# A change to a kernel

A Trainium2 kernel in raw Bass. Each change is traced through the code before it is run; then its result is given, and at the end why.

## The kernel

This version passes the check below. Parts that the changes do not touch are left out, as marked.

~~~python
import concourse.bass as bass
from concourse import mybir
from contextlib import ExitStack
F32 = mybir.dt.float32
F16 = mybir.dt.float16
I32 = mybir.dt.int32
U32 = mybir.dt.uint32
ALU = mybir.AluOpType
ACT = mybir.ActivationFunctionType
X = mybir.AxisListType.X
P = 128
N = 6250
D = 256
# ... lines 14 to 19 stand in the diff
PER_IT = 2 * HALF
# ... lines 21 to 31 stand in the diff
HC = H // P
CAP = NT * P + P
ROW = D + 4
NODE_CHAIN = 33
M_CHAIN = 2
SLOT_TILES = 2 * (-(-(2 * N // P + NEXP) // 2))
WSCALE = 64.0
def program(nc, x, src, dst, edge_weight, gnn_W1, gnn_b1, gnn_W2, gnn_b2, Wqkv, Wout, gamma,
            Wr, br, ln_g, ln_b, ffn_W1, ffn_b1, ffn_W2, ffn_b2, out):
    xn_table = nc.dram_tensor("xn_table", (N, D), F32, kind="Internal").ap()
    slots = nc.dram_tensor("slots", (NEXP * CAP + P, ROW), F32, kind="Internal").ap()
    with ExitStack() as ctx:
        base = ctx.enter_context(nc.sbuf_tensor("base", [P, NEXP], F32))
        pid = ctx.enter_context(nc.sbuf_tensor("pid", [P, 1], F32))
        ident = ctx.enter_context(nc.sbuf_tensor("ident", [P, P], F32))
        padrow = ctx.enter_context(nc.sbuf_tensor("padrow", [P, ROW], F32))
        banks = [ctx.enter_context(nc.psum_tensor(f"bank{i}", [P, 512], F32)) for i in range(8)]
        with ExitStack() as part:
            nodes_and_edges(nc, part, banks, base, pid, ident, padrow, xn_table, slots, x, src, dst, edge_weight,
                            gnn_W1, gnn_b1, gnn_W2, gnn_b2, Wqkv, Wout, gamma, Wr, br, out)
        with ExitStack() as part:
            experts(nc, part, banks, base, pid, ident, padrow, slots, ln_g, ln_b, ffn_W1, ffn_b1, ffn_W2, ffn_b2, out)
class Chain:
    def __init__(self, eng, sem, start=0):
        self.eng, self.sem, self.start, self.n = eng, sem, start, 0
    def did(self, ins):
        ins.then_inc(self.sem, 1)
        self.n += 1
    def __call__(self, ins):
        self.did(ins)
        self.eng.wait_ge(self.sem, self.start + self.n)
def nodes_and_edges(nc, part, banks, base, pid, ident, padrow, xn_table, slots, x, src, dst, edge_weight,
                    gnn_W1, gnn_b1, gnn_W2, gnn_b2, Wqkv, Wout, gamma, Wr, br, out):
    def sb(name, shape, dt=F32):
        return part.enter_context(nc.sbuf_tensor(name, shape, dt))
    def sem(name):
        return part.enter_context(nc.semaphore(name))
    acc_flat = sb("acc", [P, KC * ACCN])
    acc = acc_flat[:, :].rearrange("p (c n) -> p c n", c=KC)
    xall = acc_flat[:, 0:NT * D].rearrange("p (t d) -> p t d", d=D)
    st6 = sb("st6", [P, NT, 6])
    mean = sb("mean", [P, NT])
    rstd = sb("rstd", [P, NT])
    tmp49 = sb("tmp49", [P, NT])
# ... lines 76 to 79 left out
    kmax = sb("kmax", [P, KC])
    e_raw = sb("e_raw", [P, EB, P], I32)
    s_raw = sb("s_raw", [P, EB, P], I32)
    e_blk = sb("e_blk", [P, EB, P])
# ... lines 84 to 98 stand in the diff
    hot = [sb(f"hot{h}", [P, HALF, W]) for h in range(2)]
    gidx = sb("gidx", [P, 1], I32)
    gdw = sb("gdw", [P, 2])
    ghot = sb("ghot", [P, P])
    iota = sb("iota", [P, P])
# ... lines 104 to 158 left out
    slot = sb("slot", [P, 2], I32)
    tok = sb("tok", [P, 1])
    psE = [banks[0], banks[1]]
    psT = banks[2]
# ... lines 163 to 165 left out
    s_x = [sem(f"s_xload{g}") for g in range(7)]
    s_w = sem("s_w")
    s_e = sem("s_e")
    s_gp = sem("s_gp")
# ... lines 170 to 175 stand in the diff
    s_stored = sem("s_stored")
    s_xsTp = sem("s_xsTp")
    s_xsT = sem("s_xsT")
    s_kT = sem("s_kT")
    s_km = sem("s_km")
    s_wt = sem("s_wt")
    s_wtc = sem("s_wtc")
    s_nk = sem("s_nk")
# ... lines 184 to 189 stand in the diff
    s_table = sem("s_table")
    s_idx = sem("s_idx")
    s_got = [[sem(f"s_got{h}_{k}") for k in range(HALF)] for h in range(2)]
    s_mult = sem("s_mult")
    s_added = sem("s_added")
    s_ch = sem("s_ch")
# ... lines 196 to 237 left out
    NW = 14
    NCONST = 8
    def rows_of(t):
        return LAST if isinstance(t, int) and t == FULL else P
# ... lines 242 to 247 stand in the diff
        for g in range(6):
            sp.dma_start(xall[:, 8 * g:8 * g + 8, :],
                         x[8 * g * P:8 * (g + 1) * P, :].rearrange("(t p) d -> p t d", p=P)).then_inc(s_x[g], 16)
        sp.wait_ge(s_const, 3)
        sp.dma_start(xall[0:LAST, FULL, :], x[FULL * P:N, :]).then_inc(s_x[6], 16)
        with sp.Fori(0, 6) as g:
            for h in range(2):
                sp.wait_ge(s_xs, 2 * g + h + 1)
                sp.dma_start(xn_table[bass.ds((2 * g + h) * 4 * P, 4 * P), :].rearrange("(t p) d -> p t d", p=P),
# ... lines 257 to 260 left out
        sp.dma_start(xn_table[FULL * P:N, :], xs[0:LAST, 0, 0, :]).then_inc(s_tab[0], 16)
        sp.wait_ge(s_tab[0], 16 * 7)
        sp.dma_start(out[N:N + P, :], zeros[:, 0:D]).then_inc(s_out, 16)
        sp.sem_inc(s_table, 1)
        def context_load(t, c):
            rows = rows_of(t)
            sp.wait_ge(s_cT, t + 1)
            sp.dma_start(xin[0:rows, c % 2, :], xn_table[bass.ds(t * P, rows), :]).then_inc(s_cl[c % 2], 16)
        def node_load(t):
            rows = rows_of(t)
            sp.wait_ge(s_nT, t + 1)
            sp.dma_start(xn_in[0:rows, :], xn_table[bass.ds(t * P, rows), :]).then_inc(s_nl, 16)
            sp.wait_ge(s_x2free, t + 1)
            sp.dma_start(x_in[0:rows, :], x[bass.ds(t * P, rows), :]).then_inc(s_nlx, 16)
        def node_store(t):
            rows = rows_of(t)
            sp.wait_ge(s_x2, t + 1)
            sp.dma_start(out[bass.ds(t * P, rows), :], x2[0:rows, :]).then_inc(s_out, 16)
        with sp.Fori(0, CTX_IT) as i:
            for c in range(CTX):
                context_load(i * CTX + c, c)
        context_load(FULL, 0)
        with sp.Fori(0, FULL) as t:
            node_load(t)
            node_store(t)
        node_load(FULL)
        node_store(FULL)
        sp.wait_ge(s_out, 16 * NT + 16)
    @block.gpsimd
    def _(pool):
        def diagonal(buf, op, fill, pattern, mult, base_=0):
            return pool.affine_select(out=buf, in_=buf, compare_op=op, fill=fill, base=base_, pattern=pattern,
                                      channel_multiplier=mult)
        pool.memset(ident[:, :], 0.0).then_inc(s_gp, 1)
        pool.memset(tri[:, :], 1.0).then_inc(s_gp, 1)
        pool.iota(iota[:, :], pattern=[[1, P]], base=0, channel_multiplier=0,
                  allow_small_or_imprecise_dtypes=True).then_inc(s_gp, 1)
        pool.iota(pid[:, :], pattern=[[0, 1]], base=0, channel_multiplier=1,
                  allow_small_or_imprecise_dtypes=True).then_inc(s_gp, 1)
        pool.iota(iota8[:, :], pattern=[[1, NEXP]], base=0, channel_multiplier=0,
                  allow_small_or_imprecise_dtypes=True).then_inc(s_gp, 1)
        pool.iota(base[:, :], pattern=[[CAP, NEXP]], base=0, channel_multiplier=0,
                  allow_small_or_imprecise_dtypes=True).then_inc(s_gp, 1)
        pool.iota(floor_[:, :], pattern=[[P, EB]], base=0, channel_multiplier=1,
# ... lines 305 to 313 stand in the diff
            pool.dma_start(slots[NEXP * CAP + k * P // 2:NEXP * CAP + (k + 1) * P // 2, :], padrow[r, :]).then_inc(s_sc[k], 16)
        pool.wait_ge(s_flag, 1)
        pool.wait_ge(s_table, 1)
        bad = pool.value_load(flag[0:1, 0:1], min_val=0, max_val=1)
        with pool.If(bad):
            with pool.Fori(0, ET) as t:
                pool.wait_ge(s_gi, t + 1)
                pool.sem_inc(s_hold, 1)
                pool.indirect_dma_start(out=got[0][:, 0, :], out_offset=None, in_=xn_table[:, :],
                                        in_offset=bass.IndirectOffsetOnAxis(ap=gidx[:, 0:1], axis=0)).then_inc(s_gg, 16)
        def gathers(i, h):
            pool.wait_ge(s_idx, 2 * i + h + 1)
            pool.sem_inc(s_hold, 1)
            for k in range(HALF):
                pool.indirect_dma_start(out=got[h][:, k, :], out_offset=None, in_=xn_table[:, :],
                                        in_offset=bass.IndirectOffsetOnAxis(ap=idx[h][:, k:k + 1], axis=0)
                                        ).then_inc(s_got[h][k], 16)
        def scatters(t):
            rows = rows_of(t)
            pool.wait_ge(s_slot, t + 2)
            pool.sem_inc(s_hold, 1)
# ... lines 335 to 360 stand in the diff
        act.dma_start(wraw[:, 0, :, :], two(gnn_W1)).then_inc(s_w, 16)
        act.dma_start(wraw[:, 1, :, :], two(gnn_W2)).then_inc(s_w, 16)
        act.dma_start(wout[:, :, :], two(Wout)).then_inc(s_w, 16)
        act.dma_start(wr[:, :, :], two(Wr)).then_inc(s_w, 16)
# ... lines 365 to 370 left out
        def group_copy(g, h):
            act.wait_ge(s_xsTp, g + 3)
            act.wait_ge(s_kT, g + 1)
            for c in range(KC):
                last = act.activation(xsT[:, h, c, :], banks[c][:, :], ACT.Copy)
            last.then_inc(s_xsT, 1)
        with act.Fori(0, 6) as g:
# ... lines 378 to 381 left out
        for c in range(KC):
            last = act.activation(xsT[:, 0, c, 0:P], banks[c][:, 0:P], ACT.Copy)
        last.then_inc(s_xsT, 1)
        for m, wt in enumerate((w1T, w2T)):
            act.wait_ge(s_wt, m + 1)
            act.activation(wt[:, :, :].rearrange("p c n -> p (c n)"), banks[4 + m][:, :], ACT.Copy).then_inc(s_wtc, 1)
        def context(t, c):
# ... lines 389 to 392 left out
            act.activation(xT[:, h, :, 0:rows], psTc[h][:, 0:256].rearrange("p (c n) -> p c n", c=KC)[:, :, 0:rows],
                           ACT.Copy).then_inc(s_cx, 1)
        def context_exp(t, c):
# ... lines 396 to 400 left out
            act.activation(v[0:rows, h, :], psKV[h][0:rows, D:2 * D], ACT.Copy).then_inc(s_cek, 1)
# ... lines 402 to 408 left out
        context_exp(FULL, 0)
        def node(t):
            rows = rows_of(t)
            act.wait_ge(s_nT, t + 2)
            act.activation(nT[:, :, 0:rows], psT[:, 0:256].rearrange("p (c n) -> p c n", c=KC)[:, :, 0:rows],
                           ACT.Copy).then_inc(s_nTc, 1)
# ... lines 415 to 417 left out
            act.activation(gr[0:rows, :], banks[4][0:rows, 0:D], ACT.Copy).then_inc(s_gr, 1)
# ... lines 419 to 421 left out
            act.activation(qT[:, :, 0:rows], psT[:, 256:512].rearrange("p (c n) -> p c n", c=KC)[:, :, 0:rows],
                           ACT.Copy).then_inc(s_qTc, 1)
# ... lines 424 to 430 left out
            act.activation(x2T[:, :, 0:rows], banks[7][:, 0:256].rearrange("p (c n) -> p c n", c=KC)[:, :, 0:rows],
                           ACT.Copy).then_inc(s_x2Tc, 1)
            act.wait_ge(s_d, t + 1)
            act.activation(gt[0:rows, 1:2], gt[0:rows, 0:1], ACT.Exp).then_inc(s_ed, 1)
        with act.Fori(0, FULL) as t:
            node(t)
        node(FULL)
# ... lines 438 to 443 stand in the diff
        dve.memset(negk[:, :], 0.0).then_inc(s_const, 1)
        dve.memset(padrow[:, 0:D], 0.0).then_inc(s_const, 1)
        dve.memset(padrow[:, D + 1:ROW], 0.0).then_inc(s_const, 1)
# ... lines 447 to 460 stand in the diff
        one(dve.tensor_tensor(tmp49[:, :], tmp49[:, :], tmp49[:, :], ALU.mult))
        one(dve.tensor_scalar(tmp49[:, :], tmp49[:, :], 0.25, 1e-5, op0=ALU.mult, op1=ALU.add))
        one(dve.tensor_tensor(rstd[:, :], st6[:, :, 2], st6[:, :, 5], ALU.add))
        dve.scalar_tensor_tensor(out=tmp49[:, :], in0=rstd[:, :], scalar=1.0 / D, in1=tmp49[:, :],
                                 op0=ALU.mult, op1=ALU.add).then_inc(s_var, 1)
        dve.wait_ge(s_std, 1)
        one(dve.reciprocal(rstd[:, :], rstd[:, :]))
        def normalise(t, h, k):
            return dve.tensor_scalar(xs[:, h, k, :], xall[:, bass.ds(t, 1), :].rearrange("p a d -> p (a d)"),
                                     mean[:, bass.ds(t, 1)], rstd[:, bass.ds(t, 1)], op0=ALU.subtract, op1=ALU.mult)
        def key_max(g, cols):
            dve.wait_ge(s_kT, g + 3)
            for c in range(KC):
                last = dve.reduce_max(kmaxg[:, c, bass.ds(g, 1)], banks[2 + c][:, 0:cols], axis=X)
# ... lines 475 to 482 left out
        with dve.Fori(0, 5) as g:
# ... lines 484 to 491 left out
        normalise(FULL, 0, 0).then_inc(s_xs, 1)
# ... lines 493 to 495 left out
        dve.memset(acc_flat[:, :], 0.0).then_inc(s_dve, 1)
        one.n += 1
        one(dve.reduce_max(kmax[:, :], kmaxg[:, :, :], axis=X))
        dve.tensor_scalar(kmax[:, :], kmax[:, :], -1.0, None, op0=ALU.mult).then_inc(s_nk, 1)
        dve.wait_ge(s_nkc, 1)
# ... lines 501 to 537 stand in the diff
            with dve.Fori(0, ET) as t:
                dve.tensor_scalar(gidx[:, :], srcT[:, bass.ds(t, 1)], 0.0, None, op0=ALU.add).then_inc(s_gi, 1)
                dve.tensor_scalar(gdw[:, 0:1], dabT[:, bass.ds(t, 1)], 0.0, None, op0=ALU.add)
                dve.tensor_scalar(gdw[:, 1:2], wallT[:, bass.ds(t, 1)], 0.0, None, op0=ALU.add)
                dve.memset(node0[:, :], 0.0).then_inc(s_gc, 1)
                dve.wait_ge(s_gc, t * (3 * NT + 1) + 1)
                dve.sem_inc(s_holdv, 1)
                with dve.Fori(0, NT) as n:
                    done = t * (3 * NT + 1) + 1 + n * 3
                    dve.tensor_scalar(ghot[:, :], iota[:, :], node0[:, 0:1], gdw[:, 0:1], op0=ALU.add, op1=ALU.is_equal).then_inc(s_gc, 1)
                    dve.wait_ge(s_gc, done + 1)
                    dve.tensor_scalar(ghot[:, :], ghot[:, :], gdw[:, 1:2], None, op0=ALU.mult).then_inc(s_gc, 1)
                    dve.wait_ge(s_gc, done + 2)
                    dve.sem_inc(s_gd, 1)
                    dve.tensor_scalar(node0[:, :], node0[:, :], float(P), None, op0=ALU.add)
                    dve.wait_ge(s_gm, t * NT + n + 1)
# ... lines 554 to 593 stand in the diff
            rows = rows_of(t)
            r = slice(0, rows)
            ch = Chain(dve, s_dve, CH0 + M_CHAIN + t * NODE_STEPS)
            dve.wait_ge(s_nTc, t + 1)
            dve.scalar_tensor_tensor(out=sT[:, :, 0:rows], in0=nT[:, :, 0:rows], scalar=1.0,
                                     in1=acc[:, :, bass.ds(t * P, rows)], op0=ALU.add, op1=ALU.mult).then_inc(s_sT, 1)
# ... lines 600 to 602 left out
            ch(dve.reduce_max(hd[r, 0, :], q8, axis=X))
            dve.tensor_tensor(qs8, q8, hd[r, 0, :].unsqueeze(2).to_broadcast([rows, HEADS, DH]), ALU.subtract).then_inc(s_qs, 1)
            dve.wait_ge(s_eq, t + 1)
            ch(dve.reduce_sum(hd[r, 1, :], eq8, axis=X))
            ch(dve.reciprocal(hd[r, 2, :], hd[r, 1, :]))
            dve.tensor_tensor(qn8, eq8, hd[r, 2, :].unsqueeze(2).to_broadcast([rows, HEADS, DH]), ALU.mult).then_inc(s_qn, 1)
            dve.wait_ge(s_gr, t + 1)
            dve.scalar_tensor_tensor(out=gl[r, :], in0=gr[r, :], scalar=0.2, in1=gr[r, :], op0=ALU.mult, op1=ALU.max).then_inc(s_lk, 1)
# ... lines 611 to 613 left out
            ch(dve.bn_stats(bn[r, 0, :], banks[6][r, 0:D]))
            dve.sem_inc(s_holdv, 1)
            ch(dve.bn_aggr(mv[r, 0, :], bn[r, 0, :]))
            dve.tensor_scalar(ss[r, 1:2], mv[r, 0, 1:2], 1e-5, None, op0=ALU.add).then_inc(s_v, 1)
# ... lines 618 to 620 left out
            ch.did(dve.tensor_scalar(t2[r, :], banks[6][r, 0:D], mv[r, 0, 0:1], rs[r, 1:2], op0=ALU.subtract, op1=ALU.mult))
            dve.wait_ge(s_nlx, 16 * t + 16)
            dve.scalar_tensor_tensor(out=t1[r, :], in0=gl[r, :], scalar=rs[r, 0:1], in1=x_in[r, :],
                                     op0=ALU.mult, op1=ALU.add).then_inc(s_x2free, 1)
# ... lines 625 to 628 left out
            dve.tensor_tensor(x2[r, :], t1[r, :], t3[r, :], ALU.add).then_inc(s_x2, 1)
            dve.wait_ge(s_x2, t + 1)
            for k, (a, b) in ((1, (x2, x2n)), (2, (x2n, row))):
# ... lines 632 to 634 left out
                dve.tensor_scalar(ss[r, k + 1:k + 2], mv[r, k, 1:2], 1e-5, None, op0=ALU.add).then_inc(s_v, 1)
# ... lines 636 to 650 left out
            dve.tensor_tensor(gt[r, 0:1], top[r, 1:2], top[r, 0:1], ALU.subtract).then_inc(s_d, 1)
# ... lines 652 to 655 left out
            dve.tensor_tensor(oh[r, 2, :], oh[r, 0, :], oh[r, 1, :], ALU.add).then_inc(s_both, 1)
# ... lines 657 to 674 left out
        dve.wait_ge(s_cc, NT + 2)
        one(dve.reciprocal(ksum[:, :], psC[:, D:D + KC]))
        one(dve.tensor_scalar(ksum[:, :], ksum[:, :], float(DH) ** -0.5, None, op0=ALU.mult))
        for c in range(KC):
            for b in range(P // DH):
                b_ = slice(b * DH, (b + 1) * DH)
# ... lines 681 to 683 left out
        for c in range(KC):
            last = dve.tensor_scalar(M[:, c, :], banks[6][:, c * D:(c + 1) * D], ksum[:, c:c + 1], None, op0=ALU.mult)
        last.then_inc(s_M, 1)
        assert M_CHAIN == one.start + one.n - CH0, one.n - CH0
        with dve.Fori(CTX_IT + 1, EIT) as i:
            edges(i, 0)
            node(i - (CTX_IT + 1), lambda: edges(i, 1))
        with dve.Fori(EIT - CTX_IT - 1, FULL) as t:
            node(t)
        node(FULL)
    @block.tensor
    def _(pe):
        def mm(o, lhsT, rhs, start, stop, **kw):
            return pe.matmul(o, lhsT, rhs, start=start, stop=stop, **kw)
        pe.sem_inc(s_kT, 2)
        pe.sem_inc(s_cT, 2)
        pe.sem_inc(s_ckv, 2)
        pe.sem_inc(s_cc, 2)
        pe.sem_inc(s_nT, 1)
        pe.sem_inc(s_stored, 2)
# ... lines 704 to 711 stand in the diff
                for o in range(KC):
                    last = pe.transpose(banks[4 + m][:, c * D + o * P:c * D + (o + 1) * P], wraw[:, m, o, c * P:(c + 1) * P], ident[:, :])
            last.then_inc(s_wt, 1)
        def group(g, h, tiles):
            pe.wait_ge(s_xs, g + 1)
            pe.wait_ge(s_xsT, g + 2)
            for c in range(KC):
                for k in range(tiles):
                    last = pe.transpose(banks[c][:, k * P:(k + 1) * P], xs[:, h, k, c * P:(c + 1) * P], ident[:, :])
# ... lines 721 to 723 left out
            for o in range(KC):
                for c in range(KC):
                    last = mm(banks[2 + o][:, 0:tiles * P], wqkv[:, c, D + o * P:D + (o + 1) * P],
# ... lines 727 to 730 left out
        with pe.Fori(0, 6) as g:
            for h in range(2):
                group(2 * g + h, h, 4)
        group(12, 0, 1)
        pe.wait_ge(s_nk, 1)
# ... lines 736 to 754 stand in the diff
            with pe.Fori(0, ET) as t:
                pe.wait_ge(s_gg, 16 * t + 16)
                pe.sem_inc(s_holdp, 1)
                with pe.Fori(0, NT) as n:
                    pe.wait_ge(s_gd, t * NT + n + 1)
                    for c in range(KC):
                        last = mm(banks[7][:, c * P:(c + 1) * P], got[0][:, 0, c * P:(c + 1) * P], ghot[:, :], True, True)
                    last.then_inc(s_gm, 1)
        pe.sem_inc(s_added, 2)
        pe.sem_inc(s_cx, 2)
        pe.sem_inc(s_cek, 2)
# ... lines 766 to 776 stand in the diff
            pe.wait_ge(s_cl[h], load_count(t, c))
            pe.wait_ge(s_cx, t + 1)
            for k in range(KC):
                last = pe.transpose(psTc[h][:, k * P:k * P + rows], xin[0:rows, h, k * P:(k + 1) * P], ident[0:rows, 0:rows])
            last.then_inc(s_cT, 1)
        def ctx_kv(t, c):
# ... lines 783 to 785 left out
            for k in range(KC):
                mm(psKV[h][0:rows, :], xT[:, h, k, 0:rows], wqkv[:, k, D:3 * D], k == 0, False)
            mm(psKV[h][0:rows, :], ones[0:1, 0:rows], negk[0:1, :], False, True).then_inc(s_ckv, 1)
        def ctx_sum(t, c):
            h, rows = c % 2, rows_of(t)
            last_tile = isinstance(t, int) and t == FULL
            pe.wait_ge(s_cek, t + 3)
            for k in range(KC):
                mm(psC[:, k * P:(k + 1) * P], v[0:rows, h, k * P:(k + 1) * P], ek[0:rows, h, k * P:(k + 1) * P], False, False, skip_group_check=True)
                last = mm(psC[:, D + k:D + k + 1], ek[0:rows, h, k * P:(k + 1) * P], ones[0:rows, 0:1], False, last_tile, skip_group_check=True)
            last.then_inc(s_cc, 1)
        it = [None]
        def load_count(t, c):
            return 16 * (CTX // 2) * it[0] + 16 * (c // 2) + 16
        pe.wait_ge(s_blkc, EB)
        mm(psC[:, 0:D + KC], zeros[:, 0:P], zeros[:, 0:D + KC], True, False, skip_group_check=True)
        with pe.Fori(0, CTX_IT) as i:
            it[0] = i
            edges(i, 0)
            for c in range(CTX):
                t = i * CTX + c
                ctx_T(t, c)
                if c:
                    ctx_kv(t - 1, c - 1)
                if c == CTX // 2:
# ... lines 811 to 813 left out
            t = i * CTX + CTX
            ctx_kv(t - 1, CTX - 1)
            ctx_sum(t - 2, CTX - 2)
            ctx_sum(t - 1, CTX - 1)
        it[0] = CTX_IT
        edges(CTX_IT, 0)
        ctx_T(FULL, 0)
        ctx_kv(FULL, 0)
        ctx_sum(FULL, 0)
        edges(CTX_IT, 1)
        pe.wait_ge(s_bd, 1)
        for c in range(KC):
            last = mm(banks[6][:, c * D:(c + 1) * D], bd[:, c, :], wout[:, c, :], True, True)
        last.then_inc(s_mp, 1)
        pe.wait_ge(s_M, 1)
        def node_in(t):
# ... lines 830 to 844 left out
            mm(banks[4][0:rows, 0:D], sT[:, 1, 0:rows], w2T[:, 1, :], False, True).then_inc(s_g, 1)
# ... lines 846 to 849 left out
        def node_out(t):
# ... lines 851 to 863 left out
            mm(lo, ones[0:1, 0:rows], br_row[0:1, :], False, True).then_inc(s_lg, 1)
            pe.wait_ge(s_both, t + 1)
            mm(banks[7][0:rows, 264:264 + NEXP], tri[0:rows, 0:rows], oh[0:rows, 2, :], True, True)
            mm(banks[7][:, 272:272 + NEXP], ones[0:rows, :], oh[0:rows, 2, :], True, True).then_inc(s_rank, 1)
# ... lines 868 to 877 left out
def experts(nc, part, banks, base, pid, ident, padrow, slots, ln_g, ln_b, ffn_W1, ffn_b1, ffn_W2, ffn_b2, out):
    def sb(name, shape, dt=F32):
        return part.enter_context(nc.sbuf_tensor(name, shape, dt))
    def sem(name):
        return part.enter_context(nc.semaphore(name))
# ... lines 883 to 895 left out
    ends = sb("ends", [P, NEXP])
# ... lines 897 to 908 left out
    xh, xl = (sb(n, [P, 2, KC, P], F16) for n in ("xh", "xl"))
# ... lines 910 to 916 left out
    psT = [banks[0], banks[7]]
# ... lines 918 to 920 left out
    s_ch = sem("f_ch")
# ... lines 922 to 936 left out
    s_T = sem("f_T")
    s_xh = sem("f_xh")
    s_xl = sem("f_xl")
    s_H = sem("f_H")
# ... lines 941 to 949 left out
    JT = SLOT_TILES // 2
    block = part.enter_context(nc.Block())
    @block.sync
    def _(sp):
# ... lines 954 to 966 left out
        with sp.Fori(0, JT) as i:
            for h in range(2):
# ... lines 969 to 971 left out
                sp.dma_start(xe[:, h, :], slots[bass.ds(r, P), :]).then_inc(s_xe[h], 16)
    @block.gpsimd
    def _(pool):
        pool.iota(ks[:, :], pattern=[[P, NT]], base=0, channel_multiplier=0,
                  allow_small_or_imprecise_dtypes=True).then_inc(s_c, 1)
        pool.iota(js[:, :], pattern=[[1, SLOT_TILES]], base=0, channel_multiplier=0,
                  allow_small_or_imprecise_dtypes=True).then_inc(s_c, 1)
        pool.iota(reg0[:, :], pattern=[[CAP, NEXP]], base=0, channel_multiplier=0,
                  allow_small_or_imprecise_dtypes=True).then_inc(s_c, 1)
        pool.wait_ge(s_pad, 1)
        for e in range(NEXP):
            pool.indirect_dma_start(out=slots[:, :], out_offset=bass.IndirectOffsetOnAxis(ap=padi[:, e:e + 1], axis=0),
                                    in_=padrow[:, :], in_offset=None).then_inc(s_padded, 16)
        with pool.Fori(0, JT) as i:
            for h in range(2):
# ... lines 987 to 994 left out
                pool.indirect_dma_start(out=out[:, :], out_offset=bass.IndirectOffsetOnAxis(ap=toki[h][:, 0:1], axis=0),
                                        in_=yg[:, h, :], in_offset=None, compute_op=ALU.add).then_inc(s_add, 16)
            pool.wait_ge(s_add, 32 * i + 32)
            pool.sem_inc(s_g, 1)
    @block.scalar
    def _(act):
        for e in range(NEXP):
            act.wait_ge(s_w1s, e + 1)
# ... lines 1003 to 1012 stand in the diff
            for c in range(4):
# ... lines 1014 to 1034 stand in the diff
        dve.wait_ge(s_c, 3)
        ch(dve.tensor_tensor(cnt[:, :], base[:, :], reg0[:, :], ALU.subtract))
        ch(dve.tensor_scalar(padf[:, :], base[:, :], pid[:, 0:1], None, op0=ALU.add))
        dve.tensor_copy(padi[:, :], padf[:, :]).then_inc(s_pad, 1)
        ch(dve.tensor_tensor(big[:, :, 0:NT], cnt[:, :].unsqueeze(2).to_broadcast([P, NEXP, NT]),
                             ks[:, :].unsqueeze(1).to_broadcast([P, NEXP, NT]), ALU.is_gt))
        ch(dve.reduce_sum(tiles[:, :], big[:, :, 0:NT], axis=X))
        ch(dve.tensor_copy(ends[:, 0:1], tiles[:, 0:1]))
        for e in range(1, NEXP):
            ch(dve.tensor_tensor(ends[:, e:e + 1], ends[:, e - 1:e], tiles[:, e:e + 1], ALU.add))
        ch(dve.tensor_tensor(big[:, :, :], js[:, :].unsqueeze(1).to_broadcast([P, NEXP, SLOT_TILES]),
                             ends[:, :].unsqueeze(2).to_broadcast([P, NEXP, SLOT_TILES]), ALU.is_ge))
        ch(dve.reduce_sum(ej[:, :], big[:, :, :].rearrange("p e j -> p j e"), axis=X))
        ch(dve.tensor_tensor(big[:, :, :], big[:, :, :], tiles[:, :].unsqueeze(2).to_broadcast([P, NEXP, SLOT_TILES]), ALU.mult))
        ch(dve.reduce_sum(sj[:, :], big[:, :, :].rearrange("p e j -> p j e"), axis=X))
        ch(dve.tensor_tensor(sj[:, :], js[:, :], sj[:, :], ALU.subtract))
        ch(dve.tensor_scalar(sj[:, :], sj[:, :], float(P), None, op0=ALU.mult))
        ch(dve.scalar_tensor_tensor(out=ro[:, :], in0=ej[:, :], scalar=float(CAP), in1=sj[:, :], op0=ALU.mult, op1=ALU.add))
        ch(dve.tensor_scalar(ro[:, :], ro[:, :], float(NEXP * CAP), None, op0=ALU.min))
        ch(dve.tensor_copy(roff[:, :], ro[:, :]))
        ch(dve.tensor_scalar(sj[:, :], ej[:, :], float(NEXP - 1), None, op0=ALU.min))
# ... lines 1056 to 1062 left out
        for e in range(NEXP):
            dve.wait_ge(s_pb, e + 1)
            ch(dve.tensor_tensor(b1[:, e * HC:(e + 1) * HC], b1[:, e * HC:(e + 1) * HC], banks[1][:, (e % 2) * HC:(e % 2) * HC + HC], ALU.add))
            for c in range(KC):
                last = dve.tensor_scalar(w1s[:, c * H:(c + 1) * H], w1s[:, c * H:(c + 1) * H], gT[:, c, e:e + 1], WSCALE,
                                         op0=ALU.mult, op1=ALU.mult)
            last.then_inc(s_w1s, 1)
            dve.wait_ge(s_hi, e + 1)
            dve.tensor_tensor(w1l[:, e * W1N:(e + 1) * W1N], w1s[:, :], w1h[:, e * W1N:(e + 1) * W1N], ALU.subtract)
            dve.wait_ge(s_hi2, e + 1)
            dve.scalar_tensor_tensor(out=w2l[:, e * W2N:(e + 1) * W2N], in0=w2s[:, :], scalar=WSCALE,
                                     in1=w2h[:, e * W2N:(e + 1) * W2N], op0=ALU.mult, op1=ALU.subtract).then_inc(s_lo, 1)
# ... lines 1075 to 1078 left out
        dve.sem_inc(s_H, 4)
        dve.sem_inc(s_hh, 2)
        def split_x(j, h):
            dve.wait_ge(s_xe[h], 16 * (j // 2 if isinstance(j, int) else pair(j, h)) + 16)
            dve.tensor_scalar(gates[:, bass.ds(j, 1)], xe[:, h, D + 1:D + 2], ej[:, bass.ds(j, 1)], None, op0=ALU.is_equal).then_inc(s_gt, 1)
            dve.tensor_scalar(tokf[:, bass.ds(j, 1)], xe[:, h, D:D + 1], 0.0, None, op0=ALU.add)
# ... lines 1085 to 1090 stand in the diff
        at = [None, None]
        def pair(j, h):
            return at[h]
        def split_h(j, h):
            dve.wait_ge(s_Y, j + 1)
            for m in range(2):
# ... lines 1097 to 1099 left out
                last = dve.tensor_tensor(hl[:, h, 4 * m:4 * m + 4, :], h32[:, h, 4 * m:4 * m + 4, :], hh[:, h, 4 * m:4 * m + 4, :], ALU.subtract)
            last.then_inc(s_hl, 1)
        def gated(j, h, i):
            e = dve.value_load(eidx[0:1, bass.ds(j, 1)], min_val=0, max_val=NEXP - 1)
            dve.wait_ge(s_Y, j + 3)
            dve.scalar_tensor_tensor(out=y[:, h, :], in0=psY[h][:, 0:D], scalar=1.0 / WSCALE,
                                     in1=b2[:, bass.ds(e * D, D)], op0=ALU.mult, op1=ALU.add).then_inc(s_y1, 1)
            dve.wait_ge(s_y1, j + 1)
            dve.wait_ge(s_g, i + 1)
            dve.tensor_scalar(toki[h][:, :], tokf[:, bass.ds(j, 1)], 0.0, None, op0=ALU.add)
            dve.tensor_scalar(yg[:, h, :], y[:, h, :], gates[:, bass.ds(j, 1)], None, op0=ALU.mult).then_inc(s_y, 1)
        split_x(0, 0)
        split_x(1, 1)
        split_h(0, 0)
        with dve.Fori(0, JT - 1) as i:
            at[0] = i + 1
            split_x(2 * i + 2, 0)
# ... lines 1117 to 1126 left out
    def _(pe):
        pe.sem_inc(s_T, 2)
# ... lines 1129 to 1146 left out
        def transposes(j, h, i):
# ... lines 1148 to 1151 left out
            last.then_inc(s_T, 1)
        def up(j, h, between=None):
# ... lines 1154 to 1156 left out
            for m in range(2):
                for c in range(4):
                    first = True
                    for k in range(KC):
                        at = bass.ds(e + (k * H + (4 * m + c) * P), P)
                        for w, xp in ((w1h, xh), (w1h, xl), (w1l, xh)):
                            last = pe.matmul(psH[h][m][:, c * P:(c + 1) * P], w[:, at], xp[:, h, k, :], start=first,
                                             stop=k == KC - 1 and w is w1l)
                            first = False
                last.then_inc(s_H, 1)
# ... lines 1167 to 1211 left out
~~~

## The check

Each version is built for the chip and then run in the instruction-level simulator with its race detector on. The run must end, and the outputs must be finite and agree with the reference within bounds. A version can fail by a data race, a semaphore race, a deadlock, NaN or inf, wrong values, a read of memory that it has not written, or a refusal by the build. The simulator fills memory that was never written with NaN and refuses most reads of bytes that still belong to an earlier tile. The race detector takes semaphore waits and drains, with what follows from them, as order. Queue order serves between TensorE's matmuls and transposes, except in the row-tile case below; on another engine it does not order a compute instruction's write after an earlier compute instruction's read, whatever the distance. It also counts as data races, when nothing orders them, two engines on one PSUM bank and 32-partition quadrant, reads included; two matmuls from different row tiles of one tiling mode into one bank and quadrant; and two Pool instructions in which different Q7 cores both read or both write the same 16 partitions, the cores being counted from each operand's start partition. A wait on an engine's compute instruction covers its earlier compute instructions. Most reads of SBUF or PSUM bytes last written under another tensor's name are refused, padding included.

## Change 1, to the kernel above

~~~diff
--- before.py
+++ after.py
@@ -14,6 +14,7 @@
 KC = D // P
 NT = -(-N // P)
 FULL = N // P
+LAG = 8
 LAST = N - FULL * P
 E = 106250
 HALF = 8
@@ -21,11 +22,12 @@
 EIT = -(-E // (P * PER_IT))
 ET = EIT * PER_IT
 EB = -(-ET // P)
-W = 32
+GROUP = 4
+W = 64
 ACCN = NT * P + W
 HEADS = 8
 DH = D // HEADS
-CTX = 6
+CTX = 4
 CTX_IT = FULL // CTX
 NEXP = 8
 H = 1024
@@ -84,15 +86,19 @@
     s_blk = sb("s_blk", [P, EB, P])
     w_blk = sb("w_blk", [P, EB, P])
     floor_ = sb("floor_", [P, EB])
-    bad3 = sb("bad3", [P, 3, EB * P])
+    dabs = sb("dabs", [P, EB, P])
+    gbase = sb("gbase", [P, EB])
+    ends = sb("edge_ends", [P, 3, EB])
     badc = sb("badc", [P, 1])
     good = sb("good", [P, 1])
     flag = sb("flag", [P, 1], I32)
-    dst0 = sb("dst0", [1, EB * P], I32)
-    dstT = sb("dstT", [P, ET + PER_IT])
+    dst0 = sb("dst0", [1, ET // GROUP], I32)
+    dwT = sb("dwT", [P, 2, ET + PER_IT])
+    dstT, wT = dwT[:, 0, :], dwT[:, 1, :]
+    dw = [sb(f"dw{h}", [P, 2, HALF]) for h in range(2)]
+    first4 = sb("first4", [P, P])
     dabT = sb("dabT", [P, ET + PER_IT])
     srcT = sb("srcT", [P, ET + PER_IT])
-    wT = sb("wT", [P, ET + PER_IT])
     wallT = sb("wallT", [P, ET + PER_IT])
     idx = [sb(f"idx{h}", [P, HALF], I32) for h in range(2)]
     got = [sb(f"got{h}", [P, HALF, D]) for h in range(2)]
@@ -170,6 +176,7 @@
     s_const = sem("s_const")
     s_dve = sem("s_dve")
     s_var = sem("s_var")
+    s_st = sem("s_st")
     s_std = sem("s_std")
     s_xs = sem("s_xs")
     s_tab = [sem(f"s_tab{h}") for h in range(2)]
@@ -184,6 +191,9 @@
     s_nkc = sem("s_nkc")
     s_blkT = sem("s_blkT")
     s_blkc = sem("s_blkc")
+    s_raw0 = sem("s_raw0")
+    s_dabs = sem("s_dabs")
+    s_gb = sem("s_gb")
     s_bad = sem("s_bad")
     s_badb = sem("s_badb")
     s_flag = sem("s_flag")
@@ -242,6 +252,7 @@
     block = part.enter_context(nc.Block())
     @block.sync
     def _(sp):
+        sp.wait_ge(s_raw0, 1)
         sp.dma_start(e_raw[:, 0:EB - 1, :], dst[0:(EB - 1) * P * P].rearrange("(b p e) -> p b e", p=P, e=P)).then_inc(s_e, 16)
         LB = ET - (EB - 1) * P
         sp.dma_start(e_raw[0:LB, EB - 1, :], dst[(EB - 1) * P * P:ET * P].rearrange("(p e) -> p e", e=P)).then_inc(s_e, 16)
@@ -305,9 +316,12 @@
                   allow_small_or_imprecise_dtypes=True).then_inc(s_gp, 1)
         pool.iota(padrow[:, D:D + 1], pattern=[[0, 1]], base=N, channel_multiplier=1,
                   allow_small_or_imprecise_dtypes=True).then_inc(s_gp, 1)
-        pool.wait_ge(s_gp, 8)
+        pool.memset(first4[:, :], 1.0).then_inc(s_gp, 1)
+        pool.wait_ge(s_gp, 9)
         diagonal(ident[:, :], ALU.not_equal, 1.0, [[-1, P]], 1).then_inc(s_gp, 1)
         diagonal(tri[:, :], ALU.is_gt, 0.0, [[1, P]], -1).then_inc(s_gp, 1)
+        view = first4[:, :].rearrange("p (g r) -> p g r", r=GROUP)
+        diagonal(view, ALU.is_equal, 0.0, [[-GROUP, P // GROUP], [0, GROUP]], 1).then_inc(s_gp, 1)
         pool.wait_ge(s_const, 10)
         for k in range(2):
             r = slice(k * P // 2, (k + 1) * P // 2)
@@ -335,26 +349,28 @@
             for k in range(2):
                 pool.indirect_dma_start(out=slots[:, :], out_offset=bass.IndirectOffsetOnAxis(ap=slot[0:rows, k:k + 1], axis=0),
                                         in_=row[0:rows, :], in_offset=None).then_inc(s_sc[k], 16)
-        with pool.Fori(0, CTX_IT + 1) as i:
+        with pool.Fori(0, CTX_IT + 2) as i:
             gathers(i, 0)
             gathers(i, 1)
-        with pool.Fori(CTX_IT + 1, EIT) as i:
+        with pool.Fori(CTX_IT + 2, EIT) as i:
             gathers(i, 0)
+            scatters(i - (CTX_IT + 2))
             gathers(i, 1)
-            scatters(i - (CTX_IT + 1))
-        with pool.Fori(EIT - CTX_IT - 1, FULL) as t:
+        with pool.Fori(EIT - CTX_IT - 2, FULL) as t:
             scatters(t)
         scatters(FULL)
         for k in range(2):
             pool.wait_ge(s_sc[k], 16 * NT + 16)
     @block.scalar
     def _(act):
+        act.wait_ge(s_raw0, 2)
         act.dma_start(s_raw[:, 0:EB - 1, :], src[0:(EB - 1) * P * P].rearrange("(b p e) -> p b e", p=P, e=P)).then_inc(s_e, 16)
         LB = ET - (EB - 1) * P
         act.dma_start(s_raw[0:LB, EB - 1, :], src[(EB - 1) * P * P:ET * P].rearrange("(p e) -> p e", e=P)).then_inc(s_e, 16)
         act.dma_start(w_blk[:, 0:EB - 1, :], edge_weight[0:(EB - 1) * P * P].rearrange("(b p e) -> p b e", p=P, e=P)).then_inc(s_e, 16)
         act.dma_start(w_blk[0:LB, EB - 1, :], edge_weight[(EB - 1) * P * P:ET * P].rearrange("(p e) -> p e", e=P)).then_inc(s_e, 16)
-        act.dma_start(dst0[0:1, 0:ET], dst[0:ET * P].rearrange("(t e) -> e t", e=P)[0:1, :], allow_slow_non_contiguous=True).then_inc(s_e, 16)
+        act.dma_start(dst0[0:1, :], dst[0:ET * P].rearrange("(t e) -> e t", e=GROUP * P)[0:1, :],
+                      allow_slow_non_contiguous=True).then_inc(s_e, 16)
         def two(ap):
             return ap.rearrange("(c p) n -> p c n", p=P)
         act.dma_start(wqkv[:, :, :], two(Wqkv)).then_inc(s_w, 16)
@@ -438,6 +454,8 @@
     @block.vector
     def _(dve):
         one = Chain(dve, s_dve)
+        dve.memset(e_raw[:, EB - 1, :], 0).then_inc(s_raw0, 1)
+        dve.memset(s_raw[:, EB - 1, :], 0).then_inc(s_raw0, 1)
         dve.memset(xall[:, FULL, :], 0.0).then_inc(s_const, 1)
         dve.memset(ones[:, :], 1.0).then_inc(s_const, 1)
         dve.memset(zeros[:, :], 0.0).then_inc(s_const, 1)
@@ -447,14 +465,43 @@
         dve.memset(bd[:, :, :], 0.0).then_inc(s_const, 1)
         for buf in (srcT, dstT, wT):
             dve.memset(buf[:, ET:ET + PER_IT], 0.0).then_inc(s_const, 1)
+        LB = ET - (EB - 1) * P
+        dve.wait_ge(s_e, 16 * 7)
+        dve.wait_ge(s_gp, 12)
+        dve.tensor_copy(dabs[:, :, :], e_raw[:, :, :]).then_inc(s_dabs, 1)
+        one.did(dve.tensor_copy(s_blk[:, :, :], s_raw[:, :, :]))
+        one.did(dve.tensor_scalar(floor_[:, :], floor_[:, :], float(P // PER_IT), -float(P * LAG), op0=ALU.mult, op1=ALU.add))
+        dve.wait_ge(s_gb, 1)
+        one(dve.tensor_copy(gbase[:, :], banks[6][:, 0:EB]))
+        one(dve.tensor_tensor(e_blk[:, :, :], dabs[:, :, :], gbase[:, :].unsqueeze(2).to_broadcast([P, EB, P]), ALU.subtract))
+        one.did(dve.reduce_max(ends[:, 0, :], e_blk[:, :, :], axis=X))
+        one(dve.tensor_reduce(ends[:, 1, :], e_blk[:, :, :], axis=X, op=ALU.min))
+        one.did(dve.tensor_tensor(ends[:, 2, :], ends[:, 1, :], gbase[:, :], ALU.add))
+        one.did(dve.tensor_scalar(ends[:, 0, :], ends[:, 0, :], float(W), None, op0=ALU.is_ge))
+        one(dve.tensor_scalar(ends[:, 1, :], ends[:, 1, :], 0.0, None, op0=ALU.is_lt))
+        one(dve.tensor_tensor(ends[:, 2, :], ends[:, 2, :], floor_[:, :], ALU.is_lt))
+        one(dve.memset(ends[LB:P, :, EB - 1:EB], 0.0))
+        dve.reduce_max(badc[:, :], ends[:, :, :].rearrange("p k b -> p (k b)"), axis=X).then_inc(s_bad, 1)
+        for b in range(EB):
+            n = P if b < EB - 1 else LB
+            dve.wait_ge(s_blkT, b + 1)
+            dve.tensor_copy(srcT[:, b * P:b * P + n], banks[4][:, 0:n])
+            dve.tensor_copy(dstT[:, b * P:b * P + n], banks[5][:, 0:n])
+            dve.tensor_copy(dabT[:, b * P:b * P + n], banks[6][:, 0:n])
+            dve.tensor_copy(wallT[:, b * P:b * P + n], banks[7][:, 0:n]).then_inc(s_blkc, 1)
+        dve.wait_ge(s_badb, 1)
+        one(dve.reduce_max(good[:, :], banks[6][:, 0:P], axis=X))
+        one(dve.tensor_copy(flag[:, :], good[:, :]))
+        one(dve.tensor_scalar(good[:, :], good[:, :], -1.0, 1.0, op0=ALU.mult, op1=ALU.add))
+        one(dve.tensor_scalar(wT[:, 0:ET], wallT[:, 0:ET], good[:, 0:1], None, op0=ALU.mult))
+        one(dve.tensor_copy(tok[:, :], pid[:, :]))
         for g in range(6):
             dve.wait_ge(s_x[g], 16)
             with dve.Fori(8 * g, 8 * g + 8) as t:
-                dve.bn_stats(st6[:, bass.ds(t, 1), :], xall[:, bass.ds(t, 1), :]).then_inc(s_dve, 1)
+                dve.bn_stats(st6[:, bass.ds(t, 1), :], xall[:, bass.ds(t, 1), :]).then_inc(s_st, 1)
         dve.wait_ge(s_x[6], 16)
-        dve.bn_stats(st6[:, FULL, :], xall[:, FULL, :]).then_inc(s_dve, 1)
-        one.n = NT
-        dve.wait_ge(s_dve, NT)
+        dve.bn_stats(st6[:, FULL, :], xall[:, FULL, :]).then_inc(s_st, 1)
+        dve.wait_ge(s_st, NT)
         one(dve.tensor_tensor(mean[:, :], st6[:, :, 1], st6[:, :, 4], ALU.add))
         one(dve.tensor_scalar(mean[:, :], mean[:, :], 0.5, None, op0=ALU.mult))
         one(dve.tensor_tensor(tmp49[:, :], st6[:, :, 1], st6[:, :, 4], ALU.subtract))
@@ -501,37 +548,6 @@
         dve.tensor_copy(negk[0:1, 0:D], banks[6][0:1, 0:D]).then_inc(s_nkc, 1)
         dve.wait_ge(s_w, 16 * 9)
         dve.tensor_tensor(bsum[0:1, :], brow[0:1, 0, :], brow[0:1, 1, :], ALU.add).then_inc(s_wtc, 1)
-        dve.wait_ge(s_e, 16 * 7)
-        dve.wait_ge(s_gp, 10)
-        LB = ET - (EB - 1) * P
-        pieces = [(b, P if b < EB - 1 else LB) for b in range(EB)]
-        for b, n in pieces:
-            dve.tensor_copy(s_blk[0:n, b, :], s_raw[0:n, b, :])
-            one(dve.tensor_copy(e_blk[0:n, b, :], e_raw[0:n, b, :]))
-        one(dve.tensor_scalar(floor_[:, :], floor_[:, :], float(P // PER_IT), -float(P * CTX_IT), op0=ALU.mult, op1=ALU.add))
-        one(dve.memset(bad3[:, :, :], 0.0))
-        for b, n in pieces:
-            cols = slice(b * P, (b + 1) * P)
-            one(dve.tensor_scalar(bad3[0:n, 0, cols], e_blk[0:n, b, :], floor_[0:n, b:b + 1], None, op0=ALU.is_lt))
-            one(dve.tensor_copy(bad3[0:n, 1, cols], e_blk[0:n, b, :]))
-            one(dve.tensor_scalar(e_blk[0:n, b, :], e_blk[0:n, b, :], bad3[0:n, 1, b * P:b * P + 1], None, op0=ALU.subtract))
-            one(dve.tensor_scalar(bad3[0:n, 2, cols], e_blk[0:n, b, :], 0.0, None, op0=ALU.is_lt))
-            one(dve.tensor_tensor(bad3[0:n, 0, cols], bad3[0:n, 0, cols], bad3[0:n, 2, cols], ALU.max))
-            one(dve.tensor_scalar(bad3[0:n, 2, cols], e_blk[0:n, b, :], float(W), None, op0=ALU.is_ge))
-            one(dve.tensor_tensor(bad3[0:n, 0, cols], bad3[0:n, 0, cols], bad3[0:n, 2, cols], ALU.max))
-        dve.reduce_max(badc[:, :], bad3[:, 0, :], axis=X).then_inc(s_bad, 1)
-        for b, n in pieces:
-            dve.wait_ge(s_blkT, b + 1)
-            dve.tensor_copy(srcT[:, b * P:b * P + n], banks[4][:, 0:n])
-            dve.tensor_copy(dstT[:, b * P:b * P + n], banks[5][:, 0:n])
-            dve.tensor_copy(dabT[:, b * P:b * P + n], banks[6][:, 0:n])
-            dve.tensor_copy(wallT[:, b * P:b * P + n], banks[7][:, 0:n]).then_inc(s_blkc, 1)
-        dve.wait_ge(s_badb, 1)
-        one(dve.reduce_max(good[:, :], banks[6][:, 0:P], axis=X))
-        one(dve.tensor_copy(flag[:, :], good[:, :]))
-        one(dve.tensor_scalar(good[:, :], good[:, :], -1.0, 1.0, op0=ALU.mult, op1=ALU.add))
-        one(dve.tensor_scalar(wT[:, 0:ET], wallT[:, 0:ET], good[:, 0:1], None, op0=ALU.mult))
-        one(dve.tensor_copy(tok[:, :], pid[:, :]))
         dve.sem_inc(s_flag, 1)
         bad = dve.value_load(flag[0:1, 0:1], min_val=0, max_val=1)
         with dve.If(bad):
@@ -554,40 +570,35 @@
                     dve.tensor_tensor(acc[:, :, bass.ds(n * P, P)], acc[:, :, bass.ds(n * P, P)],
                                       banks[7][:, 0:256].rearrange("p (c n) -> p c n", c=KC), ALU.add).then_inc(s_gc, 1)
                     dve.wait_ge(s_gc, done + 3)
-        STEPS = 2 + HALF
-        def adds(i, h):
+        STEPS = 1 + HALF // GROUP
+        d0 = [dve.alloc_register(f"first_dst{g}") for g in range(PER_IT // GROUP)]
+        def stage(t, h, before):
+            dve.tensor_scalar(idx[h][:, :], srcT[:, bass.ds(t, HALF)], 0.0, None, op0=ALU.add)
+            dve.tensor_scalar(dw[h][:, :, :], dwT[:, :, bass.ds(t, HALF)], 0.0, None, op0=ALU.add).then_inc(s_ch, 1)
+            dve.wait_ge(s_ch, before + 1)
+            for k in range(HALF):
+                last = dve.tensor_scalar(hot[h][:, k, :], iota[:, 0:W], dw[h][:, 0, k:k + 1], dw[h][:, 1, k:k + 1],
+                                         op0=ALU.is_equal, op1=ALU.mult)
+            last.then_inc(s_idx, 1)
+        def adds(i, h, before):
+            if h == 0:
+                dve.load(d0, dst0[0:1, bass.ds(i * (PER_IT // GROUP), PER_IT // GROUP)])
             dve.wait_ge(s_mult, 2 * i + h + 1)
-            t0 = i * PER_IT + h * HALF
-            before = 4 + (2 * i + h) * STEPS
-            for k in range(HALF):
-                d0 = dve.value_load(dst0[0:1, bass.ds(t0 + k, 1)], min_val=0, max_val=N - 1)
-                if k:
-                    dve.wait_ge(s_ch, before + k)
-                view = acc[:, :, bass.ds(d0, W)]
-                dve.tensor_tensor(view, view, psE[h][:, k * 64:k * 64 + 64].rearrange("p (c w) -> p c w", c=KC),
+            for g in range(HALF // GROUP):
+                if g:
+                    dve.wait_ge(s_ch, before + g)
+                first = dve.snap(d0[h * (HALF // GROUP) + g], min_val=0, max_val=N - 1)
+                view = acc[:, :, bass.ds(first, W)]
+                dve.tensor_tensor(view, view, psE[h][:, g * KC * W:(g + 1) * KC * W].rearrange("p (c w) -> p c w", c=KC),
                                   ALU.add).then_inc(s_ch, 1)
-            dve.wait_ge(s_ch, before + HALF)
+            dve.wait_ge(s_ch, before + HALF // GROUP)
             dve.sem_inc(s_added, 1)
-        def stage_next(i, h):
-            t = (i + 1) * PER_IT + h * HALF
-            before = 4 + (2 * i + h) * STEPS + HALF
-            dve.tensor_scalar(idx[h][:, :], srcT[:, bass.ds(t, HALF)], 0.0, None, op0=ALU.add).then_inc(s_ch, 1)
-            dve.tensor_tensor(hot[h][:, :, :], iota[:, 0:W].unsqueeze(1).to_broadcast([P, HALF, W]),
-                              dstT[:, bass.ds(t, HALF)].unsqueeze(2).to_broadcast([P, HALF, W]), ALU.is_equal).then_inc(s_ch, 1)
-            dve.wait_ge(s_ch, before + 2)
-            dve.tensor_tensor(hot[h][:, :, :], hot[h][:, :, :],
-                              wT[:, bass.ds(t, HALF)].unsqueeze(2).to_broadcast([P, HALF, W]), ALU.mult).then_inc(s_idx, 1)
         def edges(i, h):
-            adds(i, h)
-            stage_next(i, h)
+            before = 2 + (2 * i + h) * STEPS
+            adds(i, h, before)
+            stage((i + 1) * PER_IT + h * HALF, h, before + HALF // GROUP)
         for h in range(2):
-            t = h * HALF
-            dve.tensor_copy(idx[h][:, :], srcT[:, t:t + HALF]).then_inc(s_ch, 1)
-            dve.tensor_tensor(hot[h][:, :, :], iota[:, 0:W].unsqueeze(1).to_broadcast([P, HALF, W]),
-                              dstT[:, t:t + HALF].unsqueeze(2).to_broadcast([P, HALF, W]), ALU.is_equal).then_inc(s_ch, 1)
-            dve.wait_ge(s_ch, 2 * h + 2)
-            dve.tensor_tensor(hot[h][:, :, :], hot[h][:, :, :],
-                              wT[:, t:t + HALF].unsqueeze(2).to_broadcast([P, HALF, W]), ALU.mult).then_inc(s_idx, 1)
+            stage(h * HALF, h, h)
         NODE_STEPS = NODE_CHAIN
         CH0 = one.start + one.n
         def node(t, between=None):
@@ -704,8 +715,21 @@
         pe.sem_inc(s_xsTp, 2)
         pe.sem_inc(s_x2free, 1)
         pe.sem_inc(s_slot, 1)
-        pe.wait_ge(s_gp, 10)
+        pe.wait_ge(s_gp, 12)
         pe.wait_ge(s_const, 10)
+        pe.wait_ge(s_dabs, 1)
+        mm(banks[6][:, 0:EB], first4[:, :], dabs[:, :, 0], True, True).then_inc(s_gb, 1)
+        pe.wait_ge(s_bad, 1)
+        LB = ET - (EB - 1) * P
+        for b in range(EB):
+            n = P if b < EB - 1 else LB
+            if b:
+                pe.wait_ge(s_blkc, b)
+            for bank, a in ((4, s_blk[0:n, b, :]), (5, e_blk[0:n, b, :]), (6, dabs[0:n, b, :]), (7, w_blk[0:n, b, :])):
+                last = pe.transpose(banks[bank][:, 0:n], a, ident[0:n, 0:n])
+            last.then_inc(s_blkT, 1)
+        pe.wait_ge(s_blkc, EB)
+        mm(banks[6][:, 0:P], badc[:, 0:1].to_broadcast([P, P]), ident[:, :], True, True).then_inc(s_badb, 1)
         pe.wait_ge(s_w, 16 * 9)
         for m in range(2):
             for c in range(KC):
@@ -736,19 +760,6 @@
         for c in range(KC):
             last = mm(banks[6][0:1, c * P:(c + 1) * P], kmax[:, c:c + 1], ident[:, :], True, True)
         last.then_inc(s_nkc, 1)
-        pe.wait_ge(s_nkc, 2)
-        pe.wait_ge(s_wtc, 3)
-        pe.wait_ge(s_bad, 1)
-        LB = ET - (EB - 1) * P
-        for b in range(EB):
-            n = P if b < EB - 1 else LB
-            if b:
-                pe.wait_ge(s_blkc, b)
-            for bank, a in ((4, s_blk[0:n, b, :]), (5, e_blk[0:n, b, :]), (6, bad3[0:n, 1, b * P:(b + 1) * P]), (7, w_blk[0:n, b, :])):
-                last = pe.transpose(banks[bank][:, 0:n], a, ident[0:n, 0:n])
-            last.then_inc(s_blkT, 1)
-        pe.wait_ge(s_blkc, EB)
-        mm(banks[6][:, 0:P], badc[:, 0:1].to_broadcast([P, P]), ident[:, :], True, True).then_inc(s_badb, 1)
         pe.wait_ge(s_flag, 1)
         bad = pe.value_load(flag[0:1, 0:1], min_val=0, max_val=1)
         with pe.If(bad):
@@ -766,11 +777,13 @@
         def edges(i, h):
             pe.wait_ge(s_added, 2 * i + h + 1)
             pe.wait_ge(s_idx, 2 * i + h + 1)
-            for k in range(HALF):
-                pe.wait_ge(s_got[h][k], 16 * i + 16)
-                for c in range(KC):
-                    last = mm(psE[h][:, k * 64 + c * W:k * 64 + (c + 1) * W], got[h][:, k, c * P:(c + 1) * P],
-                              hot[h][:, k, :], True, True)
+            for g in range(HALF // GROUP):
+                for k in range(g * GROUP, (g + 1) * GROUP):
+                    pe.wait_ge(s_got[h][k], 16 * i + 16)
+                    for c in range(KC):
+                        last = mm(psE[h][:, (g * KC + c) * W:(g * KC + c + 1) * W], got[h][:, k, c * P:(c + 1) * P],
+                                  hot[h][:, k, :], g == 0 and k == 0 and c == 0, k == HALF - 1 and c == KC - 1,
+                                  skip_group_check=True)
             last.then_inc(s_mult, 1)
         def ctx_T(t, c):
             h, rows = c % 2, rows_of(t)
@@ -1003,10 +1016,6 @@
             act.activation(w1h[:, e * W1N:(e + 1) * W1N], w1s[:, :], ACT.Copy).then_inc(s_hi, 1)
             act.wait_ge(s_l[1], 16 * e + 16)
             act.activation(w2h[:, e * W2N:(e + 1) * W2N], w2s[:, :], ACT.Copy, scale=WSCALE).then_inc(s_hi2, 1)
-        def split_x(j, h):
-            act.wait_ge(s_T, j + 3)
-            act.wait_ge(s_H, 2 * j + 2)
-            act.activation(xh[:, h, :, :].rearrange("p c n -> p (c n)"), psT[h][:, 0:256], ACT.Copy).then_inc(s_xh, 1)
         def gelu(j, h, m, e8):
             act.wait_ge(s_H, 2 * j + 5 + m)
             act.sem_inc(s_hold, 1)
@@ -1014,21 +1023,16 @@
                 last = act.activation(h32[:, h, 4 * m + c, :], psH[h][m][:, c * P:(c + 1) * P], ACT.Gelu,
                                       bias=b1[:, bass.ds(e8 + (4 * m + c), 1)], scale=1.0 / WSCALE)
             last.then_inc(s_gelu, 1)
-        def tile(j, h, more=True):
+        def tile(j, h):
             act.wait_ge(s_hl, j + 1)
             act.sem_inc(s_hold, 1)
             e8 = act.value_load(eidx[0:1, bass.ds(j, 1)], min_val=0, max_val=NEXP - 1) * HC
             gelu(j, h, 0, e8)
-            if more:
-                split_x(j + 1, 1 - h)
             gelu(j, h, 1, e8)
         act.wait_ge(s_tab, 1)
-        split_x(0, 0)
-        with act.Fori(0, JT - 1) as i:
+        with act.Fori(0, JT) as i:
             tile(2 * i, 0)
             tile(2 * i + 1, 1)
-        tile(SLOT_TILES - 2, 0)
-        tile(SLOT_TILES - 1, 1, more=False)
     @block.vector
     def _(dve):
         ch = Chain(dve, s_ch)
@@ -1085,6 +1089,9 @@
             dve.wait_ge(s_gt, j + 1)
             dve.scalar_tensor_tensor(out=gates[:, bass.ds(j, 1)], in0=gates[:, bass.ds(j, 1)], scalar=xe[:, h, D + 3:D + 4],
                                      in1=xe[:, h, D + 2:D + 3], op0=ALU.mult, op1=ALU.add)
+            dve.wait_ge(s_T, j + 3)
+            dve.wait_ge(s_H, 2 * j + 2)
+            dve.tensor_copy(xh[:, h, :, :].rearrange("p c n -> p (c n)"), psT[h][:, 0:256]).then_inc(s_xh, 1)
             dve.wait_ge(s_xh, j + 1)
             dve.tensor_tensor(xl[:, h, :, :].rearrange("p c n -> p (c n)"), psT[h][:, 0:256],
                               xh[:, h, :, :].rearrange("p c n -> p (c n)"), ALU.subtract).then_inc(s_xl, 1)
~~~

### Trace

1. The diff, hunk by hunk.
 - Constants: LAG=8, GROUP=4, W 32→64 (ACCN grows by 32), CTX 6→4, so CTX_IT = 48//4 = 12.
 - Buffers: `bad3` and the separate `dstT` and `wT` go (the last two become views of `dwT`); `dabs`, `gbase`, `ends`, `dwT`, `dw`, `first4` come; `dst0` shrinks to ET//4.
 - Semaphores `s_st`, `s_raw0`, `s_dabs`, `s_gb` are added.
 - SP and ACT: first loads wait on `s_raw0`; `dst0` takes one value per 4 edge tiles.
 - Pool: `first4` memset and select, `s_gp` total 12; gather/scatter loops use CTX_IT+2 and scatter between the two gathers.
 - DVE: edge preparation moves to the front and is rewritten; bn_stats uses `s_st`; `stage`, `adds`, `edges` are rewritten.
 - PE: the gbase matmul and block transposes move first; edge matmuls accumulate 4 tiles into one PSUM window.
 - Experts: `split_x` moves its `xh` copy from ACT to DVE.

2. Constants. N=6250 gives NT=49, FULL=48, LAST=106. E/P = 830.08; PER_IT=16; E/(2048)=51.88, so EIT=52, ET=832, EB=7, LB=832-768=64. ET*P=106496 exceeds E=106250. The same slices `dst[0:...ET*P]` were used before, so the inputs are evidently padded in a part not printed; the load range is unchanged. `dst0` has 208 entries, and "(t e) -> e t" with e=512 gives 106496/512=208. It matches.

3. Front order. DVE memsets `e_raw[:, 6, :]` and `s_raw[:, 6, :]`, each raising `s_raw0`. SP waits 1, ACT waits 2. Is SP's wait of 1 met only by the first memset? The increments come from one engine in order, so value 1 means the e_raw memset. The DMA then writes rows 0:64 of block 6, ordered after it. `w_blk[64:128, 6]` stays unwritten, but only `w_blk[0:n]` is transposed. `s_e` reaches 7*16: two from SP, five from ACT (src 2, weights 2, dst0 1). It closes.

4. Pool counts: eight increments before, `first4` the ninth, three selects give 12. DVE and PE wait for 12. The pattern for `first4`: p − 4g == 0 keeps 1, else 0, repeated over r. So first4[p,m]=1 where p=4*(m//4). The matmul first4.T @ dabs[:,:,0] gives dst of row 4*(m//4): the first edge of the group. The select is in place on `view`; the memset is waited by `s_gp` 9. `dabs[:, :, 0]` is a strided moving operand with 7 columns. Rows 64:128 of block 6 are zero, so no NaN.

5. Does DVE wait for pool 12 before Pool can give it, with Pool waiting on DVE? Pool's `s_const` wait of 10 stands after the selects. DVE emits its s_const increments before `dve.wait_ge(s_e, ...)`. SP waits for `s_const` 3 only after its e_raw loads. PE waits `s_const` 10, then `s_dabs` 1, then signals `s_gb`; DVE then proceeds. ACT's own work sits before `s_var`. No cycle.

6. `floor_` iota is among the pool constants, done before 12. The transformed value is b*P*(8)+8p−1024: `floor_` = (128b+p)*8 − 1024. Edge tile T=128b+p is in iteration T//16; node tile t is consumed at iteration t+CTX_IT+2-ish. Nodes processed before iteration i number about i−14, plus partial. Requirement: dst first window ≥ the node rows already read. Tile T has i=T/16, floor 8T−1024 = 128(i−8)+8(T mod 16). So node tiles below i−8 may be closed to it, and node t starts after t+8 iterations at the earliest allowed.

7. DVE's node loop is printed unchanged: `with dve.Fori(CTX_IT + 1, EIT) as i: edges(i, 0); node(i - (CTX_IT + 1), lambda: edges(i, 1))`. With CTX_IT=12 node t runs at i=t+13; node reads acc before edges(i,1) possibly. Tiles in i then have dst ≥ 128(i−8) > 128(i−13)+128. Safe. EIT−13=39 nodes in the loop, the rest 39..47 and FULL follow.

8. Pool versus this: gathers in i=0..13 run with no scatter; at i≥14, gathers(i,0), scatters(i−14), gathers(i,1). scatters t needs `s_slot` t+2, given by node t (DVE i=t+13). Does DVE need gathers(i,1) with i ahead? Node t=i−14 runs at iteration i−1 of DVE, which contains edges(i−1,1), whose gathers(i−1,1) precede. Node i−14 finishes without gathers(i,1). It closes. Pool's `s_idx` for gathers(i,0) is 2i+1, produced by stage in edges(i−1,0), before the node. Loop end: 52−14=38 scatters in the loop (t=0..37), then Fori(38,48) gives t=38..47, then FULL. Covered. `s_hold` is incremented.

9. DVE context phase: PE runs edges(i,0) for i<12 and, at `c == CTX // 2`, omitted lines (edges(i,1) presumably), then after the loop edges(12,0) and edges(12,1). DVE's own earlier edges are in omitted lines. `load_count` = 16*(CTX//2)*it + 16*(c//2)+16: CTX=4 gives 2 loads per buffer per iteration, matching c%2. c=0,2 go to buffer 0. Even CTX is right.

10. `one` chain: previously one.n=NT after bn_stats on s_dve; now bn_stats uses s_st, 48+1=49, waited. `one` starts at 0, and each one/did increments. `memset(acc_flat).then_inc(s_dve,1); one.n += 1` then a `one(...)` waits. CH0 is computed from one.n. Consistent.

11. Chained DVE reads. `one.did(tensor_copy s_blk)`, `one.did(floor_)`, then `one(gbase)` waits for all 3. `e_blk` needs dabs: `s_dabs` is not waited by DVE directly, but a PE chain gives it: s_gb follows PE's wait on s_dabs. Covered. `reduce_max(ends[:,0])` and min(ends 1) wait together; `ends[:,2]` = ends1+gbase did; `ends[:,0]` is_ge; `one(ends1 is_lt)` writes ends 1 while the earlier tensor_tensor reads ends 1: a write after a read with no wait between on the same engine. By the check, "on another engine it does not order a write after an earlier read, whatever the distance". The lines are `one.did(dve.tensor_tensor(ends[:, 2, :], ends[:, 1, :], gbase...))`, `one.did(... ends[:, 0, :] ...)`, `one(dve.tensor_scalar(ends[:, 1, :], ends[:, 1, :], 0.0, ...is_lt))`. The first read of ends 1 and the later write of ends 1 have no semaphore between them, as `did` only increments. The wait comes after the write. The case is a possible race by the stated rule.

12. Is any order supplied otherwise? No wait stands between the three instructions and there is no drain. The same-engine case appears elsewhere in the kernel: `dve.tensor_scalar(node0...)` after ghot reads waits on `s_gc`, done + 1, so the author does wait there. In `stage`, `idx[h]` is rewritten after Pool read it: ordered via s_got→PE→s_mult→DVE. `dw[h]` is rewritten by the next stage after the last `hot` instructions read it: those increment s_idx, and PE waits s_idx before s_mult, which DVE waits. Closed, so this kernel takes care there.

13. Is `good` similar? `one(tensor_copy(flag, good))` then good rewritten after a wait. Fine. `ends[LB:P, :, 6:7]` memset starts at partition 64, after waits. The `is_lt` on ends 2 is waited. Block loop copies: psum banks 4..7 are reused by PE after `s_blkc`. PE's bank 6 badc matmul follows `s_blkc` 7. `banks[6]` gbase read is complete before s_bad. Fine.

14. Edge PSUM: 2 groups*2*64=256 columns in psE. Only the first matmul starts; the others find bits clear and overwrite, then add, as the Trainium skill's PSUM page states. One `first_mm` per bank suffices here, as every edge matmul writes all 128 partitions. `s_ch`: stage(0)→1, stage(1)→2, each step is 1+2=3, before=2+3q. Matches. `d0` registers hold 4 values for 16 tiles. Correct.

15. Window: W=64 covers 512 sorted edges, about 30 nodes at 17 per node; otherwise the flag path runs. Experts: DVE's xh copy waits s_T j+3 and s_H 2j+2 (pre-incremented 4). For j+2 staged ahead this is PE's up(j), already the order needed by `xl`; `psT` read by one engine now. `tile` drops only that work.

16. Forecast: the read of `ends[:, 1, :]` followed by its rewrite with no wait is present on every schedule and is met early in the run, before any edge work; everything else traced closes. The overlap is small, and the outcome rests on the check's rule for same-engine write after read. The forecast is a data race.

Verdict before the run: it fails with a data race (chance of passing: 22 in 100).

### Result

The version failed with a data race.

~~~text
PsumBankConflict: PSUM bank conflict (core 0): PE WRITE(bank5) and the earlier Activation READ(bank5) both use PSUM bank 5, partitions 0-31, and nothing orders them: the earlier instruction is Activation instruction #43 and engine PE is only synchronized with Activation instructions through #41.
Prior Instruction I-455 : ACT Activation wait:S[s_wt]>=2 out=[dt.float32@w2T_set:[[512, 128], [1, 512]]] in=[dt.float32@bank5_set:[[512, 128], [1, 512]], 0, 1, 0] func=ActivationFunctionType.Copy  update:S[s_wtc]++1
Current Instruction I-1959 :  PE Matmult wait:S[s_blkc]>=7 out=[dt.float32@bank5_set:[[512, 128], [1, 258]]] in=[dt.float32@zeros_set:[[258, 128], [1, 258]], dt.float32@zeros_set:[[258, 128], [1, 128]]] start_tensor_calc=True stop_tensor_calc=False tile_size=(128, 128) tile_position=(0, 0) 
~~~

## Trying a fix

PE instruction I-1959 writes bank5: the `zeros` matmul after `pe.wait_ge(s_blkc, EB)`, 7. Activation #43 (I-455) is the `w2T` copy out of bank5, the second `s_wtc` increment. PE is ordered only through Activation #41. The change moved the block transposes and `s_blkc` ahead of the weight transposes, so `s_blkc` no longer follows that copy, and deleted `pe.wait_ge(s_wtc, 3)`, which covered both weight copies and `bsum`. The adjacent `s_nkc` wait, covering the DVE read of bank 6 for `negk`, went too. A repair must order PE after the bank 5 read; the point after the `s_nkc` matmuls precedes every later user. The missing order also shows in `ends[:, 1, :]`, read and then rewritten without a wait (step 11); `one` supplies it.

~~~diff
--- before.py
+++ after.py
@@ -477,5 +477,5 @@
         one.did(dve.reduce_max(ends[:, 0, :], e_blk[:, :, :], axis=X))
         one(dve.tensor_reduce(ends[:, 1, :], e_blk[:, :, :], axis=X, op=ALU.min))
-        one.did(dve.tensor_tensor(ends[:, 2, :], ends[:, 1, :], gbase[:, :], ALU.add))
+        one(dve.tensor_tensor(ends[:, 2, :], ends[:, 1, :], gbase[:, :], ALU.add))
         one.did(dve.tensor_scalar(ends[:, 0, :], ends[:, 0, :], float(W), None, op0=ALU.is_ge))
         one(dve.tensor_scalar(ends[:, 1, :], ends[:, 1, :], 0.0, None, op0=ALU.is_lt))
@@ -761,4 +761,6 @@
             last = mm(banks[6][0:1, c * P:(c + 1) * P], kmax[:, c:c + 1], ident[:, :], True, True)
         last.then_inc(s_nkc, 1)
+        pe.wait_ge(s_nkc, 2)
+        pe.wait_ge(s_wtc, 3)
         pe.wait_ge(s_flag, 1)
         bad = pe.value_load(flag[0:1, 0:1], min_val=0, max_val=1)
~~~

`s_wtc` reaches 3 only after both weight copies and `bsum`, and `s_nkc` reaches 2 after `negk` is copied. DVE and ACT reach these increments without needing later PE work, so no cycle arises. Changing `one.did` to `one` leaves the `s_dve` count unchanged. The remaining risk is a later fault, hidden so far, in the expert part, where the `xh` copy moved to DVE, or in left-out lines. A pass is more likely than not. Chance of passing: 80 in 100.

The patched version passed the check.

The run confirms that the restored waits close the bank 5 fault, though the patched version was not run on a chip. The patch cures it. It adds some order not shown to be needed: `pe.wait_ge(s_wtc, 3)` already covers the earlier `negk` copy through `bsum`. The `ends` lines are a separate matter from the deleted waits: the message names only bank 5, and no run tested that hunk alone.

## Why change 1 failed

The rule is the check's: two engines on one PSUM bank and quadrant need an order. Before the change, `pe.wait_ge(s_wtc, 3)` stood ahead of the block transposes and supplied it. The Trainium skill's PSUM page says hardware does not arbitrate and colliding reads return wrong data; zeroing first would also spoil `w2T`. The hazard is real on a chip, where only timing would keep the two apart (not run).

The trace in hindsight. The data race was reached by a wrong cause. Step 16 decided it with the `ends[:, 1, :]` rewrite, "present on every schedule". PE waits for `s_bad`, which follows those lines, before the block transposes, so the failing run had passed them and reported nothing there; why is not shown, and the patched version adds a wait between them. Step 16 is also false in "everything else traced closes": the bank 5 pair was open. Step 1 lists the moved transposes but not the deleted `s_wtc` and `s_nkc` waits, and step 13 tests banks 4 to 7 against `s_blkc`, never against ACT's later `w1T` and `w2T` copies. Step 9 guessed at left-out lines. The recounted numbers of steps 2, 3, 8 and 14 hold: 208 entries, 7 loads, 38 scatters, 256 columns.

To carry over. When a block of work on an engine moves earlier, list each wait deleted with it and find which later reads and writes it ordered, in PSUM or SBUF; a wait left at the old place may already be met and order nothing.
